# A change to a kernel

A Trainium2 kernel in raw Bass. Each change is traced through the code before it is run; then its result is given, and at the end why.

## The inputs

The reference program's inputs, by name, type and shape:

~~~text
L0_attn_x: float32 [4, 1024, 128]
L0_attn_w_q: float32 [128, 128]
L0_attn_w_k: float32 [128, 128]
L0_attn_w_v: float32 [128, 128]
L0_attn_w_o: float32 [128, 128]
L0_ffn_Wqkv: float32 [6, 128, 3072]
L0_ffn_q_scale: float32 [6, 64]
L0_ffn_k_scale: float32 [6, 64]
L0_ffn_Wo: float32 [6, 1024, 128]
L0_ffn_ln_g: float32 [6, 128]
L0_ffn_ln_b: float32 [6, 128]
L0_ffn_W1: float32 [6, 128, 682]
L0_ffn_b1: float32 [6, 682]
L0_ffn_W2: float32 [6, 341, 128]
L0_ffn_b2: float32 [6, 128]
~~~

## The kernel

This version passes the check below. Parts that the changes do not touch are left out, as marked.

~~~python
import numpy as np
import concourse.bass as bass
from concourse import mybir
from contextlib import ExitStack
F32 = mybir.dt.float32
BF16 = mybir.dt.bfloat16
ACT = mybir.ActivationFunctionType
ALU = mybir.AluOpType
AX = mybir.AxisListType
B, S, D = 4, 1024, 128
P = 128
T = S // P
CH = 512
C = S // CH
HA, DA = 16, 8
SCALE_A = 1.0 / float(np.sqrt(DA))
TERMS_Q = [0, 0, 1, 1, 0, 2]
TERMS_K = [0, 1, 0, 1, 2, 0]
SHIFT_ROW = 96
EPS = 1e-5
L, HB, DB, WIN = 6, 16, 64, 32
NP = HB // 2
SPAN = P + WIN
DI = 341
NJ = 3
DIP = NJ * P
HALF = DB
EXP_LN_SET = "natural_log_exp_and_others"
CONSTS = 4 * P + 3 * SPAN
ITEMS = 14
DVE_ITEMS = (0, 1, 2, 3, 4, 5, 6, 7, 10, 11, 12, 13)
ACT_ITEMS = (0, 2, 4, 6, 8, 9)
ND, NA = len(DVE_ITEMS), len(ACT_ITEMS)
def upto(items, n):
    return sum(i <= n for i in items)
def branch_a(nc, x, wA, cA, ident_d, causal_d, o_scr, xnt_scr, part_scr, m_scr):
    with ExitStack() as ctx:
        sb = lambda n, s, d=F32: ctx.enter_context(nc.sbuf_tensor(n, s, d))
        ps = lambda n: ctx.enter_context(nc.psum_tensor(n, [P, S], F32))
        sem = lambda n: ctx.enter_context(nc.semaphore(n))
# ... lines 41 to 46 left out
        sq = sb("a_sq", [P, T, D])
# ... lines 48 to 58 left out
        negm = sb("a_negm", [P, HA * T])
# ... lines 60 to 64 left out
        rec = sb("a_rec", [64, 2, CH])
# ... lines 66 to 81 left out
        scored, exped, masked, summed = sem("a_scored"), sem("a_exped"), sem("a_masked"), sem("a_summed")
        vh_ready, recd = sem("a_vh_ready"), sem("a_recd")
# ... lines 84 to 86 left out
        NDMA_STACK = 16 * 2 * len(TERMS_Q)
# ... lines 88 to 208 left out
        def _(act):
            with act.Fori(0, B) as b:
                act.wait_ge(ln, 1 + 7 * b + 6)
                nc.scalar.activation(std[:, :], var[:, :], ACT.Sqrt).then_inc(std_done, 1)
                nc.scalar.preload_act_table_set("exp_and_others")
                for part in range(3):
                    for side in range(2):
                        if part == 0:
                            act.wait_ge(parts_out, 1 + 32 * b)
                        act.wait_ge(rotated, 6 * b + 2 * part + side + 1)
                        nc.scalar.activation(parts[:, side, part, :], rest[:, side, :], ACT.Copy).then_inc(split, 1)
                act.wait_ge(v_proj, b + 1)
                nc.scalar.activation(v[:, :, :], banks[0][:, :].rearrange("p (t d) -> p t d", t=T), ACT.Copy).then_inc(v_ready, 1)
                with act.Fori(0, HA) as h:
                    g = b * HA + h
                    for kt in range(T):
                        act.wait_ge(scored, 8 * g + kt + 1)
                        if kt >= 4:
                            act.wait_ge(summed, 1 + 8 * g + kt - 3)
                        nc.scalar.activation(prob[:, kt % 4, :], banks[kt % 2][:, :], ACT.Exp, scale=SCALE_A).then_inc(exped, 1)
# ... lines 229 to 306 left out
def branch_b(nc, x, w_pair, w_oB, w_1, w_2, par_d, cB, cM, w_oA, xnt_scr, o_scr, out):
    with ExitStack() as ctx:
        sb = lambda n, s, d=F32: ctx.enter_context(nc.sbuf_tensor(n, s, d))
        ps = lambda n: ctx.enter_context(nc.psum_tensor(n, [P, S], F32))
        sem = lambda n: ctx.enter_context(nc.semaphore(n))
# ... lines 312 to 314 left out
        ident, pairsum, mean_w = (consts[:, i * P:(i + 1) * P] for i in range(3))
        cmask = consts[:, 3 * P:3 * P + 3 * SPAN].rearrange("p (m n) -> p m n", m=3)
        mask = sb("mask", [P, 3, 2, SPAN], BF16)
        identb = sb("identb", [P, P], BF16)
# ... lines 319 to 323 left out
        scales, par = sb("scales", [P, 4]), sb("par", [P, 9])
        xa, xb = sb("xa", [P, S + 1]), sb("xb", [P, S + 1])
        rcos, rsin, rsum = (sb(n, [P, 4, CH]) for n in ("rcos", "rsin", "rsum"))
        sq, ssq, lnss, rinv = (sb(n, [P, 4, CH]) for n in ("sq", "ssq", "lnss", "rinv"))
        qp = sb("qp", [P, 2, S + WIN])
        kk = sb("kk", [P, S])
        qpb = sb("qpb", [P, 2, S + WIN], BF16)
        kb = sb("kb", [P, WIN + S], BF16)
        negm = sb("negm", [P, T, 2])
        dm = sb("dm", [P, 2, S + WIN], BF16)
        va = sb("va", [P, T, 2, P])
        prob = sb("prob", [P, T, 2, SPAN])
        rec, ot = sb("rec", [P, CH]), sb("ot", [P, S])
        xcen, xsq, lnvar, rstd, xm, xnn = (t[:, 0:C, :].rearrange("p c n -> p (c n)")
                                           for t in (rcos, sq, lnss, rinv, rsin, rsum))
        gate, hid = sb("gate", [P, 2, CH]), sb("hid", [P, NJ, S])
        xtok, oa, yout = sb("xtok", [P, T, D]), sb("oa", [P, S]), sb("yout", [P, T, D])
        epsc = sb("epsc", [P, 2])
        pq, pS, po, py = (ps(n) for n in ("pq", "pS", "po", "py"))
        bank = lambda t, i: t[:, i * CH:(i + 1) * CH]
        const_in, base_in, woa_in = sem("const_in"), sem("base_in"), sem("woa_in")
        pool_init, dve_init = sem("pool_init"), sem("dve_init")
        wqk_in, wv_in, wo_in, ffw_in = sem("wqk_in"), sem("wv_in"), sem("wo_in"), sem("ffw_in")
        scales_in, xs_in, xtok_in, oa_in = sem("scales_in"), sem("xs_in"), sem("xtok_in"), sem("oa_in")
        table_ready = sem("table_ready")
        filled = sem("filled")
        dve_read, act_read = sem("dve_read"), sem("act_read")
        rot_sum = sem("rot_sum")
        ln_done, rinv_ready = sem("ln_done"), sem("rinv_ready")
        qk_ready = sem("qk_ready")
        bf_ready = sem("bf_ready")
        guard, negm_ready, diag_ready = sem("guard"), sem("negm_ready"), sem("diag_ready")
        scored, exped, valued = sem("scored"), sem("exped"), sem("valued")
        recd, o_ready, wo_done = sem("recd"), sem("o_ready"), sem("wo_done")
        xa_ready, xb_ready = sem("xa_ready"), sem("xb_ready")
        f_mean, f_cen, f_sq, f_var = sem("f_mean"), sem("f_cen"), sem("f_sq"), sem("f_var")
        f_ln, f_rstd, f_xm, f_xn = sem("f_ln"), sem("f_rstd"), sem("f_xm"), sem("f_xn")
        f_up, f_gate, f_hid, f_down = sem("f_up"), sem("f_gate"), sem("f_hid"), sem("f_down")
        straight, fin, fin_sum, out_saved = sem("straight"), sem("fin"), sem("fin_sum"), sem("out_saved")
        block = ctx.enter_context(nc.Block())
        proj_bank = lambda n: bank((pq, pS, po)[n % 6 // 2], n % 2)
        QK_BLOCKS = [(0, 0, 64), (1, 64, 128)]
        def units(eng, first, middle, last, before, after, batch_start, batch_end):
            with eng.Fori(0, B) as b:
                batch_start(b)
                with eng.Fori(0, L) as l:
                    f = b * L + l
                    before(b, l, f)
                    first(f, f * NP, l)
                    with eng.Fori(1, NP) as i:
                        middle(f, f * NP + i, l, i)
                    last(f, f * NP + NP, l)
                    after(b, l, f)
                batch_end(b)
        @block.sync
        def _(sp):
            for started in (out_saved,):
                sp.nop().then_inc(started, 1)
            sp.dma_start(consts[:, :], cM).then_inc(const_in, 16)
            sp.dma_start(base[:, :, :], cB).then_inc(base_in, 16)
            sp.dma_start(wo_a[:, :], w_oA).then_inc(woa_in, 16)
            with sp.Fori(0, B) as b:
                sp.wait_ge(fin, 1 + b)
                for lo, hi, off in ((0, 64, 0), (64, 128, 1)):
                    sp.dma_start(xa[lo:hi, off:off + S], xnt_scr[b, lo:hi, :]).then_inc(xs_in, 16)
                sp.dma_start(oa[:, :], o_scr[b]).then_inc(oa_in, 16)
                sp.wait_ge(fin_sum, 1 + b)
                sp.dma_start(xtok[:, :, :], x[b].rearrange("(t p) d -> p t d", p=P)).then_inc(xtok_in, 16)
                with sp.Fori(0, L) as l:
                    f = b * L + l
                    u = f * NP
                    sp.wait_ge(wo_done, 1 + u)
                    sp.dma_start(wqk[:, :], w_pair[l * NP, :, 0:4 * P]).then_inc(wqk_in, 16)
                    sp.dma_start(wv[:, :], w_pair[l * NP, :, 4 * P:5 * P]).then_inc(wv_in, 16)
                    sp.dma_start(wo[:, :], w_oB[l * NP]).then_inc(wo_in, 16)
                    sp.wait_ge(table_ready, 1 + 4 * f)
                    sp.dma_start(scales[:, :], par_d[l, :, 0:4]).then_inc(scales_in, 16)
                    sp.wait_ge(filled, 1 + ITEMS * u + 8)
                    sp.dma_start(wqk[:, :], w_pair[l * NP + 1, :, 0:4 * P]).then_inc(wqk_in, 16)
                    sp.wait_ge(xa_ready, 1 + f)
                    sp.dma_start(par[:, :], par_d[l, :, 4:13]).then_inc(ffw_in, 16)
                    sp.dma_start(w1[:, :], w_1[l]).then_inc(ffw_in, 16)
                    sp.dma_start(w2[:, :, :], w_2[l].rearrange("(j p) d -> p j d", p=P)).then_inc(ffw_in, 16)
                    with sp.Fori(1, NP - 1) as i:
                        sp.wait_ge(filled, 1 + ITEMS * (u + i - 1) + 10)
                        sp.dma_start(wv[:, :], w_pair[l * NP + i, :, 4 * P:5 * P]).then_inc(wv_in, 16)
                        sp.wait_ge(filled, 1 + ITEMS * (u + i) + 8)
                        sp.dma_start(wqk[:, :], w_pair[l * NP + i + 1, :, 0:4 * P]).then_inc(wqk_in, 16)
                        sp.wait_ge(wo_done, 1 + u + i)
                        sp.dma_start(wo[:, :], w_oB[l * NP + i]).then_inc(wo_in, 16)
                    sp.wait_ge(filled, 1 + ITEMS * (u + NP - 2) + 10)
                    sp.dma_start(wv[:, :], w_pair[l * NP + NP - 1, :, 4 * P:5 * P]).then_inc(wv_in, 16)
                    sp.wait_ge(wo_done, 1 + u + NP - 1)
                    sp.dma_start(wo[:, :], w_oB[l * NP + NP - 1]).then_inc(wo_in, 16)
                sp.wait_ge(fin_sum, 1 + b + 1)
                sp.dma_start(out[b].rearrange("(t p) d -> p t d", p=P), yout[:, :, :]).then_inc(out_saved, 16)
            sp.wait_ge(out_saved, 1 + 16 * B)
        @block.gpsimd
        def _(pool):
            for started in (qk_ready, rot_sum,):
                pool.nop().then_inc(started, 1)
            for t in (qp, qpb, dm):
                nc.gpsimd.memset(t[:, :, :], 0.0)
            nc.gpsimd.memset(kb[:, 0:WIN], 0.0)
            nc.gpsimd.memset(va[:, :, :, :], 1.0)
            nc.gpsimd.memset(onesb[:, :], 1.0)
            nc.gpsimd.memset(epsc[:, 0:1], EPS)
            nc.gpsimd.memset(epsc[:, 1:2], 12.0 * float(np.log(2.0)))
            nc.gpsimd.memset(zerob[:, :], 0.0).then_inc(pool_init, 1)
            pool.wait_ge(pool_init, 1)
            def add_rotated(u):
                for j in range(4):
                    pool.wait_ge(dve_read, 1 + ND * u + 2 * j + 2)
                    if j == 0:
                        pool.wait_ge(qk_ready, 1 + 6 * u)
                    nc.gpsimd.tensor_tensor(rsum[:, j, :], rcos[:, j, :], rsin[:, j, :], ALU.add).then_inc(rot_sum, 1)
            def diagonals(v):
                pool.wait_ge(negm_ready, T * v + T)
                pool.wait_ge(dve_init, 1)
                for h in range(2):
                    nc.gpsimd.tensor_tensor(dm[:, h, 0:S].rearrange("p (t n) -> p t n", t=T),
                                            identb[:, :].rearrange("p (o n) -> p o n", o=1).broadcast_to([P, T, P]),
                                            negm[:, :, h:h + 1].broadcast_to([P, T, P]), ALU.mult).then_inc(diag_ready, 1)
            def normalise(u, after_scores):
                for j in range(4):
                    pool.wait_ge(rinv_ready, 4 * u + j + 1)
                    if j == 0:
                        pool.wait_ge(rot_sum, 1 + 4 * u + 4)
                        if after_scores:
                            pool.wait_ge(scored, T * u)
                    c = j // 2
                    if j % 2 == 0:
                        for h, lo, hi in QK_BLOCKS:
                            pool.wait_ge(qk_ready, 1 + 6 * u + 3 * c + h)
                            nc.gpsimd.tensor_tensor(qp[lo:hi, h, c * CH:(c + 1) * CH], rsum[lo:hi, j, :],
                                                    rinv[lo:hi, j, :], ALU.mult).then_inc(qk_ready, 1)
                    else:
                        pool.wait_ge(qk_ready, 1 + 6 * u + 3 * c + 2)
                        nc.gpsimd.tensor_tensor(kk[:, c * CH:(c + 1) * CH], rsum[:, j, :], rinv[:, j, :],
                                                ALU.mult).then_inc(qk_ready, 1)
            def first(f, u, l):
                add_rotated(u)
                normalise(u, True)
            def middle(f, u, l, i):
                add_rotated(u)
                diagonals(u - 1)
                normalise(u, True)
            none = lambda b: None
            units(pool, first, middle, lambda f, u, l: diagonals(u - 1), lambda b, l, f: None, lambda b, l, f: None, none, none)
        @block.vector
        def _(dve):
            for started in (fin_sum, xa_ready, dve_read, o_ready,):
                dve.nop().then_inc(started, 1)
            dve.wait_ge(const_in, 16)
            nc.vector.memset(xa[64:128, 0:1], 0.0)
# ... lines 479 to 482 left out
            def rotate(u, start):
                if start is not None:
                    dve.wait_ge(table_ready, 1 + 4 * start + 4)
                dve.wait_ge(rot_sum, 1 + 4 * u)
                for n in range(8):
                    dve.wait_ge(filled, 1 + ITEMS * u + n + 1)
                    c, k = n // 4, n % 4
                    dst = (rcos, rsin)[k % 2][:, 2 * c + k // 2, :]
                    nc.vector.tensor_tensor(dst, proj_bank(n), table[:, k, c * CH:(c + 1) * CH],
                                            ALU.mult).then_inc(dve_read, 1)
            def maxima(v):
                for qt in range(T):
                    dve.wait_ge(guard, T * v + qt + 1)
                    nc.vector.tensor_reduce(negm[:, qt, :], bank(pS, qt % 2)[:, 0:2 * SPAN].rearrange("p (h n) -> p h n", h=2),
                                            axis=AX.X, op=ALU.max, negate=True).then_inc(negm_ready, 1)
            def divide(v):
                for half, src in ((0, pq), (1, po)):
                    dve.wait_ge(valued, 2 * v + half + 1)
                    dve.wait_ge(o_ready, 1 + 2 * v + half)
                    nc.vector.reciprocal(rec[0:64, :], src[64:128, 0:CH])
                    nc.vector.reciprocal(rec[64:128, :], src[0:64, CH:2 * CH]).then_inc(recd, 1)
                    dve.wait_ge(recd, 2 * v + half + 1)
                    cols = slice(half * CH, (half + 1) * CH)
                    nc.vector.tensor_tensor(ot[0:64, cols], src[0:64, 0:CH], rec[0:64, :], ALU.mult)
                    nc.vector.tensor_tensor(ot[64:128, cols], src[64:128, CH:2 * CH], rec[64:128, :],
                                            ALU.mult).then_inc(o_ready, 1)
            def clamp(u):
                for j in range(4):
                    dve.wait_ge(filled, 1 + ITEMS * u + 10 + j + 1)
                    nc.vector.tensor_scalar(ssq[:, j, :], bank(pq, j % 2), 1e-24, None, ALU.max).then_inc(dve_read, 1)
            def first(f, u, l):
                rotate(u, f)
                clamp(u)
            def middle(f, u, l, i):
                rotate(u, None)
                maxima(u - 1)
                divide(u - 1)
                clamp(u)
            def last(f, u, l):
                maxima(u - 1)
                divide(u - 1)
            def after(b, l, f):
                dve.wait_ge(wo_done, 1 + NP * f + NP)
                for c in range(C):
                    for lo, hi, off in ((0, 64, 0), (64, 128, 1)):
# ... lines 528 to 553 left out
            def batch_end(b):
# ... lines 555 to 561 left out
                nc.vector.tensor_tensor(yout[:, :, :], pq[:, :].rearrange("p (t d) -> p t d", t=T), xtok[:, :, :],
                                        ALU.add).then_inc(fin_sum, 1)
            units(dve, first, middle, last, lambda b, l, f: None, after, lambda b: None, batch_end)
        @block.scalar
        def _(act):
            for started in (table_ready,):
                act.nop().then_inc(started, 1)
            act.wait_ge(pool_init, 1)
            def squares(u, js):
                for j in js:
                    n = (0, 2, 4, 6)[j]
                    act.wait_ge(dve_read, 1 + ND * u + n + 1)
                    nc.scalar.activation(sq[:, j, :], proj_bank(n), ACT.Square).then_inc(act_read, 1)
            def round_qk(v):
                act.wait_ge(qk_ready, 1 + 6 * v + 6)
                nc.scalar.activation(kb[:, WIN:WIN + S], kk[:, :], ACT.Copy).then_inc(bf_ready, 1)
                nc.scalar.activation(qpb[:, :, 0:S], qp[:, :, 0:S], ACT.Copy).then_inc(bf_ready, 1)
            def exps(v):
                for kt in range(T):
                    act.wait_ge(scored, T * v + kt + 1)
                    nc.scalar.activation(prob[:, kt, :, :], bank(pS, kt % 2)[:, 0:2 * SPAN].rearrange("p (h n) -> p h n", h=2),
                                         ACT.Exp).then_inc(exped, 1)
            def values_norms(u):
                for n in range(2):
                    act.wait_ge(filled, 1 + ITEMS * u + 8 + n + 1)
                    src = bank(pq, n).rearrange("p (t h d) -> p t h d", t=4, h=2)
                    for h in range(2):
                        ins = nc.scalar.activation(va[:, 4 * n:4 * n + 4, h, h * 64:h * 64 + 64], src[:, :, h, :], ACT.Copy)
                    ins.then_inc(act_read, 1)
                for j in range(4):
                    act.wait_ge(dve_read, 1 + ND * u + 8 + j + 1)
                    nc.scalar.activation(lnss[:, j, :], ssq[:, j, :], ACT.Ln, scale=2.0 ** 24).then_inc(ln_done, 1)
                for j in range(4):
                    act.wait_ge(ln_done, 4 * u + j + 1)
                    if j == 0:
                        act.wait_ge(qk_ready, 1 + 6 * u)
                    nc.scalar.activation(rinv[:, j, :], lnss[:, j, :], ACT.Exp, scale=-0.5,
                                         bias=epsc[:, 1:2]).then_inc(rinv_ready, 1)
            def first(f, u, l):
                squares(u, range(4))
                values_norms(u)
            def middle(f, u, l, i):
                squares(u, (0, 1))
                round_qk(u - 1)
                squares(u, (2, 3))
                exps(u - 1)
                values_norms(u)
            def last(f, u, l):
                round_qk(u - 1)
                exps(u - 1)
            def after(b, l, f):
                for c in range(C):
                    act.wait_ge(f_cen, C * f + c + 1)
                    nc.scalar.activation(xsq[:, c * CH:(c + 1) * CH], xcen[:, c * CH:(c + 1) * CH], ACT.Square).then_inc(f_sq, 1)
                for c in range(C):
                    act.wait_ge(f_var, C * f + c + 1)
                    nc.scalar.activation(lnvar[:, c * CH:(c + 1) * CH], bank(pS, c), ACT.Ln, bias=epsc[:, 0:1]).then_inc(f_ln, 1)
                for c in range(C):
                    act.wait_ge(f_ln, C * f + c + 1)
                    nc.scalar.activation(rstd[:, c * CH:(c + 1) * CH], lnvar[:, c * CH:(c + 1) * CH], ACT.Exp,
                                         scale=-0.5).then_inc(f_rstd, 1)
                for c in range(C):
                    act.wait_ge(f_xm, C * f + c + 1)
                    if c == 0:
                        act.wait_ge(ffw_in, 48 * f + 48)
                    nc.scalar.activation(xnn[:, c * CH:(c + 1) * CH], xm[:, c * CH:(c + 1) * CH], ACT.Identity,
                                         scale=par[:, 0:1], bias=par[:, 1:2]).then_inc(f_xn, 1)
                for n in range(C * NJ):
                    j = n % NJ
                    act.wait_ge(f_up, C * NJ * f + n + 1)
                    nc.scalar.activation(gate[:, n % 2, :], (pq, pS)[n % 2][:, CH:2 * CH], ACT.Gelu,
                                         bias=par[:, 5 + j:6 + j]).then_inc(f_gate, 1)
            def before(b, l, f):
                nc.scalar.preload_act_table_set(EXP_LN_SET)
                act.wait_ge(base_in, 16)
                act.wait_ge(scales_in, 16 * f + 16)
                act.wait_ge(dve_read, 1 + ND * NP * f)
                for k in range(4):
                    nc.scalar.activation(table[:, k, :], base[:, k, :], ACT.Copy, scale=scales[:, k:k + 1]).then_inc(table_ready, 1)
            units(act, first, middle, last, before, after, lambda b: None, lambda b: None)
        @block.tensor
        def _(pe):
            for started in (fin, filled, wo_done,):
                pe.nop().then_inc(started, 1)
            pe.wait_ge(pool_init, 1)
            pe.wait_ge(dve_init, 1)
            pe.wait_ge(const_in, 16)
            pe.wait_ge(woa_in, 16)
            def project_qk(u):
                pe.wait_ge(wqk_in, 16 * u + 16)
                pe.wait_ge(dve_read, 1 + ND * u)
                for n in range(8):
                    if n >= 6:
                        pe.wait_ge(dve_read, 1 + ND * u + upto(DVE_ITEMS, n - 6))
                        pe.wait_ge(act_read, NA * u + upto(ACT_ITEMS, n - 6))
                    c, k = n // 4, n % 4
                    nc.tensor.matmul(proj_bank(n), wqk[:, k * P:(k + 1) * P], xa[:, c * CH:(c + 1) * CH],
                                     start=True, stop=True).then_inc(filled, 1)
            def project_v_and_norms(u, pq_free):
                pe.wait_ge(wv_in, 16 * u + 16)
                pq_free()
                for n in range(2):
                    for t in range(4):
                        tt = 4 * n + t
                        last = nc.tensor.matmul(bank(pq, n)[:, t * P:(t + 1) * P], xa[:, tt * P:(tt + 1) * P], wv[:, :],
                                                start=True, stop=True)
                    last.then_inc(filled, 1)
                for j in range(4):
                    n = 10 + j
                    pe.wait_ge(act_read, NA * u + upto(ACT_ITEMS, n - 2))
                    pe.wait_ge(dve_read, 1 + ND * u + upto(DVE_ITEMS, n - 2))
                    nc.tensor.matmul(bank(pq, j % 2), pairsum, sq[:, j, :], start=True, stop=True).then_inc(filled, 1)
            def attend(v, pq_free):
                pe.wait_ge(bf_ready, 2 * v + 2)
                pq_free()
                for qt in range(T):
                    if qt >= 2:
                        pe.wait_ge(negm_ready, T * v + qt - 1)
                    dst = bank(pS, qt % 2)
                    for h in range(2):
                        nc.tensor.matmul(dst[:, h * SPAN:(h + 1) * SPAN], qpb[:, h, qt * P:(qt + 1) * P],
                                         kb[:, qt * P:qt * P + SPAN], start=(h == 0), stop=False, skip_group_check=True)
                    nc.tensor.matmul(dst[:, 0:2 * SPAN], identb[:, :], mask[:, 2 if qt == 0 else 1, :, :],
                                     start=False, stop=True, skip_group_check=True).then_inc(guard, 1)
                def score(kt):
                    if kt < 2:
                        pe.wait_ge(negm_ready, T * v + T - 1 + kt)
                    else:
                        pe.wait_ge(exped, T * v + kt - 1)
                    dst = bank(pS, kt % 2)[:, 0:2 * SPAN]
                    nc.tensor.matmul(dst, kk[:, kt * P:(kt + 1) * P], qp[:, :, kt * P:kt * P + SPAN],
                                     start=True, stop=False)
                    nc.tensor.matmul(dst, identb[:, :], mask[:, 0, :, :], start=False, stop=False)
                    if kt == 0:
                        pe.wait_ge(diag_ready, 2 * v + 2)
                    nc.tensor.matmul(dst, onesb[:, :], dm[:, :, kt * P:kt * P + SPAN], start=False,
                                     stop=True).then_inc(scored, 1)
                def values(kt):
                    pe.wait_ge(exped, T * v + kt + 1)
                    if kt == 0:
                        pe.wait_ge(act_read, NA * v + NA)
                    if kt == 3:
                        pe.wait_ge(o_ready, 1 + 2 * v)
                    for half, dst in ((0, pq), (1, po)):
                        lo, hi = max(kt * P, half * CH), min(kt * P + SPAN, (half + 1) * CH)
# ... lines 707 to 719 left out
            def project_out(v):
                pe.wait_ge(o_ready, 1 + 2 * v + 2)
                pe.wait_ge(wo_in, 16 * v + 16)
                for c in range(C):
                    last = nc.tensor.matmul(bank(py, c), wo[:, :], ot[:, c * CH:(c + 1) * CH], start=False, stop=False,
                                            skip_group_check=True)
                last.then_inc(wo_done, 1)
            def batch_start(b):
                pass
# ... lines 729 to 736 left out
                                     stop=False, skip_group_check=True)
            def first(f, u, l):
                project_qk(u)
                project_v_and_norms(u, lambda: (pe.wait_ge(dve_read, 1 + ND * u + 8), pe.wait_ge(act_read, NA * u + 4)))
            def middle(f, u, l, i):
                v = u - 1
                project_qk(u)
                attend(v, lambda: (pe.wait_ge(dve_read, 1 + ND * u + 8), pe.wait_ge(act_read, NA * u + 4)))
                project_v_and_norms(u, lambda: pe.wait_ge(o_ready, 1 + 2 * v + 1))
                project_out(v)
            def last(f, u, l):
                attend(u - 1, lambda: pe.wait_ge(dve_read, 1 + ND * u))
                project_out(u - 1)
            def after(b, l, f):
                pe.wait_ge(xb_ready, f + 1)
                for c in range(C):
                    nc.tensor.matmul(bank(pq, c), mean_w, xb[:, c * CH:(c + 1) * CH], start=True, stop=True).then_inc(f_mean, 1)
                for c in range(C):
                    pe.wait_ge(f_sq, C * f + c + 1)
                    nc.tensor.matmul(bank(pS, c), mean_w, xsq[:, c * CH:(c + 1) * CH], start=True, stop=True).then_inc(f_var, 1)
                pe.wait_ge(f_xn, C * f + C)
                pe.wait_ge(ffw_in, 48 * f + 48)
                for n in range(C * NJ):
                    c, j = n // NJ, n % NJ
                    if n >= 2:
                        pe.wait_ge(f_hid, C * NJ * f + n - 1)
                    for k in range(2):
                        last = nc.tensor.matmul((pq, pS)[n % 2][:, k * CH:(k + 1) * CH],
                                                w1[:, k * DIP + j * P:k * DIP + (j + 1) * P],
                                                xnn[:, c * CH:(c + 1) * CH], start=True, stop=True)
                    last.then_inc(f_up, 1)
                for c in range(C):
                    pe.wait_ge(f_hid, C * NJ * f + (c + 1) * NJ)
                    for j in range(NJ):
                        last = nc.tensor.matmul(bank(py, c), w2[:, j, :], hid[:, j, c * CH:(c + 1) * CH],
                                                start=(j == 0), stop=(j == NJ - 1))
                    last.then_inc(f_down, 1)
# ... lines 774 to 784 left out
def build(nc, a, out):
    o_scr = nc.dram_tensor("o_scr", (B, D, S), F32).ap()
    xnt_scr = nc.dram_tensor("xnt_scr", (B, D, S), F32).ap()
    part_scr = nc.dram_tensor("part_scr", (2, 3, D, S), BF16).ap()
    m_scr = nc.dram_tensor("m_scr", (P, P), BF16).ap()
# ... lines 790 to 792 left out
def position_constants():
# ... lines 794 to 799 left out
    cA = np.stack([np.tile(np.cos(ang)[:, d // 2].T, (HA, 1)),
                   np.tile((np.sin(ang)[:, d // 2] * sign).T, (HA, 1))], 1).astype(f)
    half = np.arange(0, DB, 2, dtype=f)
# ... lines 803 to 811 left out
    cB = np.stack([np.tile(x.T, (2, 1)) for x in tabs], 1).astype(f)
# ... lines 813 to 816 left out
    first = np.where(n < WIN, off, by_query)
# ... lines 818 to 821 left out
def lay_out(i):
# ... lines 823 to 826 left out
    W = np.asarray(i["L0_ffn_Wqkv"]).reshape(L, D, 3, NP, 2, DB)
# ... lines 828 to 838 left out
    cols = lambda s: np.pad(s, ((0, 0), (0, DIP - DI))).reshape(L, NJ, P).transpose(0, 2, 1)
    par = c(np.concatenate([two(qs), two(qs[:, rot]), two(ks), two(ks[:, rot]),
                            np.asarray(i["L0_ffn_ln_g"])[:, :, None], np.asarray(i["L0_ffn_ln_b"])[:, :, None],
                            cols(b1[:, :DI]), cols(b1[:, DI:]), np.asarray(i["L0_ffn_b2"])[:, :, None]], 2))
    cA, cB, cM = position_constants()
    return {"x": c(np.asarray(i["L0_attn_x"])), "wA": wA, "w_oA": c(np.asarray(i["L0_attn_w_o"]).T), "w_pair": w_pair,
            "w_oB": w_oB, "w_1": w_1, "w_2": w_2, "par": par, "cA": cA, "cB": cB, "cM": cM}
def kernel(**inputs):
# ... lines 847 to 850 left out
    aps = {n: nc.dram_tensor(f"in_{n}", v.shape, mybir.dt.from_np(v.dtype), kind="ExternalInput").ap()
           for n, v in arrays.items()}
    out = nc.dram_tensor("out", (B, S, D), F32, kind="ExternalOutput").ap()
# ... lines 854 to 857 left out
~~~

## The check

Each version is built for the chip and then run in the instruction-level simulator with its race detector on. The run must end, and the outputs must be finite and agree with the reference within bounds. A version can fail by a data race, a semaphore race, a deadlock, NaN or inf, wrong values, a read of memory that it has not written, or a refusal by the build. The simulator fills memory that was never written with NaN and refuses most reads of bytes that still belong to an earlier tile. The race detector takes semaphore waits and drains, with what follows from them, as order. Queue order serves between TensorE's matmuls and transposes, except in the row-tile case below; on another engine it does not order a compute instruction's write after an earlier compute instruction's read, whatever the distance. It also counts as data races, when nothing orders them, two engines on one PSUM bank and 32-partition quadrant, reads included; two matmuls from different row tiles of one tiling mode into one bank and quadrant; and two Pool instructions in which different Q7 cores both read or both write the same 16 partitions, the cores being counted from each operand's start partition. A wait on an engine's compute instruction covers its earlier compute instructions. Most reads of SBUF or PSUM bytes last written under another tensor's name are refused, padding included.

## Change 1, to the kernel above

~~~diff
--- before.py
+++ after.py
@@ -28,8 +28,8 @@
 EXP_LN_SET = "natural_log_exp_and_others"
 CONSTS = 4 * P + 3 * SPAN
 ITEMS = 14
-DVE_ITEMS = (0, 1, 2, 3, 4, 5, 6, 7, 10, 11, 12, 13)
-ACT_ITEMS = (0, 2, 4, 6, 8, 9)
+DVE_ITEMS = (0, 1, 2, 3, 4, 5, 6, 7, 8, 9, 10, 11)
+ACT_ITEMS = (0, 2, 4, 6, 12, 13)
 ND, NA = len(DVE_ITEMS), len(ACT_ITEMS)
 def upto(items, n):
     return sum(i <= n for i in items)
@@ -333,7 +333,7 @@
         dm = sb("dm", [P, 2, S + WIN], BF16)
         va = sb("va", [P, T, 2, P])
         prob = sb("prob", [P, T, 2, SPAN])
-        rec, ot = sb("rec", [P, CH]), sb("ot", [P, S])
+        rec, lnden, ot = sb("rec", [P, 2, CH]), sb("lnden", [P, 2, CH]), sb("ot", [P, S])
         xcen, xsq, lnvar, rstd, xm, xnn = (t[:, 0:C, :].rearrange("p c n -> p (c n)")
                                            for t in (rcos, sq, lnss, rinv, rsin, rsum))
         gate, hid = sb("gate", [P, 2, CH]), sb("hid", [P, NJ, S])
@@ -353,8 +353,9 @@
         qk_ready = sem("qk_ready")
         bf_ready = sem("bf_ready")
         guard, negm_ready, diag_ready = sem("guard"), sem("negm_ready"), sem("diag_ready")
+        rec_ready, lnden_done = sem("rec_ready"), sem("lnden_done")
         scored, exped, valued = sem("scored"), sem("exped"), sem("valued")
-        recd, o_ready, wo_done = sem("recd"), sem("o_ready"), sem("wo_done")
+        o_ready, wo_done = sem("o_ready"), sem("wo_done")
         xa_ready, xb_ready = sem("xa_ready"), sem("xb_ready")
         f_mean, f_cen, f_sq, f_var = sem("f_mean"), sem("f_cen"), sem("f_sq"), sem("f_var")
         f_ln, f_rstd, f_xm, f_xn = sem("f_ln"), sem("f_rstd"), sem("f_xm"), sem("f_xn")
@@ -382,6 +383,7 @@
             sp.dma_start(consts[:, :], cM).then_inc(const_in, 16)
             sp.dma_start(base[:, :, :], cB).then_inc(base_in, 16)
             sp.dma_start(wo_a[:, :], w_oA).then_inc(woa_in, 16)
+            sp.dma_start(scales[:, :], par_d[0, :, 0:4]).then_inc(scales_in, 16)
             with sp.Fori(0, B) as b:
                 sp.wait_ge(fin, 1 + b)
                 for lo, hi, off in ((0, 64, 0), (64, 128, 1)):
@@ -396,8 +398,8 @@
                     sp.dma_start(wqk[:, :], w_pair[l * NP, :, 0:4 * P]).then_inc(wqk_in, 16)
                     sp.dma_start(wv[:, :], w_pair[l * NP, :, 4 * P:5 * P]).then_inc(wv_in, 16)
                     sp.dma_start(wo[:, :], w_oB[l * NP]).then_inc(wo_in, 16)
-                    sp.wait_ge(table_ready, 1 + 4 * f)
-                    sp.dma_start(scales[:, :], par_d[l, :, 0:4]).then_inc(scales_in, 16)
+                    sp.wait_ge(table_ready, 1 + 4 * f + 4)
+                    sp.dma_start(scales[:, :], par_d[l + 1, :, 0:4]).then_inc(scales_in, 16)
                     sp.wait_ge(filled, 1 + ITEMS * u + 8)
                     sp.dma_start(wqk[:, :], w_pair[l * NP + 1, :, 0:4 * P]).then_inc(wqk_in, 16)
                     sp.wait_ge(xa_ready, 1 + f)
@@ -405,13 +407,13 @@
                     sp.dma_start(w1[:, :], w_1[l]).then_inc(ffw_in, 16)
                     sp.dma_start(w2[:, :, :], w_2[l].rearrange("(j p) d -> p j d", p=P)).then_inc(ffw_in, 16)
                     with sp.Fori(1, NP - 1) as i:
-                        sp.wait_ge(filled, 1 + ITEMS * (u + i - 1) + 10)
+                        sp.wait_ge(filled, 1 + ITEMS * (u + i))
                         sp.dma_start(wv[:, :], w_pair[l * NP + i, :, 4 * P:5 * P]).then_inc(wv_in, 16)
                         sp.wait_ge(filled, 1 + ITEMS * (u + i) + 8)
                         sp.dma_start(wqk[:, :], w_pair[l * NP + i + 1, :, 0:4 * P]).then_inc(wqk_in, 16)
                         sp.wait_ge(wo_done, 1 + u + i)
                         sp.dma_start(wo[:, :], w_oB[l * NP + i]).then_inc(wo_in, 16)
-                    sp.wait_ge(filled, 1 + ITEMS * (u + NP - 2) + 10)
+                    sp.wait_ge(filled, 1 + ITEMS * (u + NP - 1))
                     sp.dma_start(wv[:, :], w_pair[l * NP + NP - 1, :, 4 * P:5 * P]).then_inc(wv_in, 16)
                     sp.wait_ge(wo_done, 1 + u + NP - 1)
                     sp.dma_start(wo[:, :], w_oB[l * NP + NP - 1]).then_inc(wo_in, 16)
@@ -420,7 +422,7 @@
             sp.wait_ge(out_saved, 1 + 16 * B)
         @block.gpsimd
         def _(pool):
-            for started in (qk_ready, rot_sum,):
+            for started in (rot_sum,):
                 pool.nop().then_inc(started, 1)
             for t in (qp, qpb, dm):
                 nc.gpsimd.memset(t[:, :, :], 0.0)
@@ -438,41 +440,24 @@
                         pool.wait_ge(qk_ready, 1 + 6 * u)
                     nc.gpsimd.tensor_tensor(rsum[:, j, :], rcos[:, j, :], rsin[:, j, :], ALU.add).then_inc(rot_sum, 1)
             def diagonals(v):
-                pool.wait_ge(negm_ready, T * v + T)
-                pool.wait_ge(dve_init, 1)
-                for h in range(2):
-                    nc.gpsimd.tensor_tensor(dm[:, h, 0:S].rearrange("p (t n) -> p t n", t=T),
-                                            identb[:, :].rearrange("p (o n) -> p o n", o=1).broadcast_to([P, T, P]),
-                                            negm[:, :, h:h + 1].broadcast_to([P, T, P]), ALU.mult).then_inc(diag_ready, 1)
-            def normalise(u, after_scores):
-                for j in range(4):
-                    pool.wait_ge(rinv_ready, 4 * u + j + 1)
-                    if j == 0:
-                        pool.wait_ge(rot_sum, 1 + 4 * u + 4)
-                        if after_scores:
-                            pool.wait_ge(scored, T * u)
-                    c = j // 2
-                    if j % 2 == 0:
-                        for h, lo, hi in QK_BLOCKS:
-                            pool.wait_ge(qk_ready, 1 + 6 * u + 3 * c + h)
-                            nc.gpsimd.tensor_tensor(qp[lo:hi, h, c * CH:(c + 1) * CH], rsum[lo:hi, j, :],
-                                                    rinv[lo:hi, j, :], ALU.mult).then_inc(qk_ready, 1)
-                    else:
-                        pool.wait_ge(qk_ready, 1 + 6 * u + 3 * c + 2)
-                        nc.gpsimd.tensor_tensor(kk[:, c * CH:(c + 1) * CH], rsum[:, j, :], rinv[:, j, :],
-                                                ALU.mult).then_inc(qk_ready, 1)
-            def first(f, u, l):
-                add_rotated(u)
-                normalise(u, True)
+                for part in range(2):
+                    tiles = slice(part * T // 2, (part + 1) * T // 2)
+                    pool.wait_ge(negm_ready, T * v + (part + 1) * T // 2)
+                    if part == 0:
+                        pool.wait_ge(dve_init, 1)
+                    for h in range(2):
+                        nc.gpsimd.tensor_tensor(dm[:, h, part * CH:(part + 1) * CH].rearrange("p (t n) -> p t n", n=P),
+                                                identb[:, :].rearrange("p (o n) -> p o n", o=1).broadcast_to([P, T // 2, P]),
+                                                negm[:, tiles, h:h + 1].broadcast_to([P, T // 2, P]),
+                                                ALU.mult).then_inc(diag_ready, 1)
             def middle(f, u, l, i):
                 add_rotated(u)
                 diagonals(u - 1)
-                normalise(u, True)
             none = lambda b: None
-            units(pool, first, middle, lambda f, u, l: diagonals(u - 1), lambda b, l, f: None, lambda b, l, f: None, none, none)
+            units(pool, lambda f, u, l: add_rotated(u), middle, lambda f, u, l: diagonals(u - 1), lambda b, l, f: None, lambda b, l, f: None, none, none)
         @block.vector
         def _(dve):
-            for started in (fin_sum, xa_ready, dve_read, o_ready,):
+            for started in (fin_sum, xa_ready, dve_read, o_ready, qk_ready,):
                 dve.nop().then_inc(started, 1)
             dve.wait_ge(const_in, 16)
             nc.vector.memset(xa[64:128, 0:1], 0.0)
@@ -495,32 +480,46 @@
                     dve.wait_ge(guard, T * v + qt + 1)
                     nc.vector.tensor_reduce(negm[:, qt, :], bank(pS, qt % 2)[:, 0:2 * SPAN].rearrange("p (h n) -> p h n", h=2),
                                             axis=AX.X, op=ALU.max, negate=True).then_inc(negm_ready, 1)
-            def divide(v):
-                for half, src in ((0, pq), (1, po)):
-                    dve.wait_ge(valued, 2 * v + half + 1)
-                    dve.wait_ge(o_ready, 1 + 2 * v + half)
-                    nc.vector.reciprocal(rec[0:64, :], src[64:128, 0:CH])
-                    nc.vector.reciprocal(rec[64:128, :], src[0:64, CH:2 * CH]).then_inc(recd, 1)
-                    dve.wait_ge(recd, 2 * v + half + 1)
-                    cols = slice(half * CH, (half + 1) * CH)
-                    nc.vector.tensor_tensor(ot[0:64, cols], src[0:64, 0:CH], rec[0:64, :], ALU.mult)
-                    nc.vector.tensor_tensor(ot[64:128, cols], src[64:128, CH:2 * CH], rec[64:128, :],
-                                            ALU.mult).then_inc(o_ready, 1)
+            def divide(v, half):
+                src = (pq, po)[half]
+                cols = slice(half * CH, (half + 1) * CH)
+                dve.wait_ge(rec_ready, 2 * v + half + 1)
+                nc.vector.tensor_tensor(ot[0:64, cols], src[0:64, 0:CH], rec[0:64, half, :], ALU.mult)
+                nc.vector.tensor_tensor(ot[64:128, cols], src[64:128, CH:2 * CH], rec[64:128, half, :],
+                                        ALU.mult).then_inc(o_ready, 1)
+            def normalise(u):
+                for n, j in enumerate((1, 3, 0, 2)):
+                    c = j // 2
+                    if n == 0:
+                        dve.wait_ge(rinv_ready, 4 * u + 4)
+                        dve.wait_ge(rot_sum, 1 + 4 * u + 4)
+                        dve.wait_ge(scored, 1 + T * u)
+                    if j % 2 == 0:
+                        for h, lo, hi in QK_BLOCKS:
+                            nc.vector.tensor_tensor(qp[lo:hi, h, c * CH:(c + 1) * CH], rsum[lo:hi, j, :],
+                                                    rinv[lo:hi, j, :], ALU.mult).then_inc(qk_ready, 1)
+                    else:
+                        nc.vector.tensor_tensor(kk[:, c * CH:(c + 1) * CH], rsum[:, j, :], rinv[:, j, :],
+                                                ALU.mult).then_inc(qk_ready, 1)
             def clamp(u):
                 for j in range(4):
-                    dve.wait_ge(filled, 1 + ITEMS * u + 10 + j + 1)
+                    dve.wait_ge(filled, 1 + ITEMS * u + 8 + j + 1)
                     nc.vector.tensor_scalar(ssq[:, j, :], bank(pq, j % 2), 1e-24, None, ALU.max).then_inc(dve_read, 1)
             def first(f, u, l):
                 rotate(u, f)
                 clamp(u)
+                normalise(u)
             def middle(f, u, l, i):
                 rotate(u, None)
                 maxima(u - 1)
-                divide(u - 1)
                 clamp(u)
+                divide(u - 1, 0)
+                divide(u - 1, 1)
+                normalise(u)
             def last(f, u, l):
                 maxima(u - 1)
-                divide(u - 1)
+                divide(u - 1, 0)
+                divide(u - 1, 1)
             def after(b, l, f):
                 dve.wait_ge(wo_done, 1 + NP * f + NP)
                 for c in range(C):
@@ -572,43 +571,60 @@
                     n = (0, 2, 4, 6)[j]
                     act.wait_ge(dve_read, 1 + ND * u + n + 1)
                     nc.scalar.activation(sq[:, j, :], proj_bank(n), ACT.Square).then_inc(act_read, 1)
-            def round_qk(v):
-                act.wait_ge(qk_ready, 1 + 6 * v + 6)
+            def round_qk(u):
+                act.wait_ge(qk_ready, 1 + 6 * u + 2)
                 nc.scalar.activation(kb[:, WIN:WIN + S], kk[:, :], ACT.Copy).then_inc(bf_ready, 1)
-                nc.scalar.activation(qpb[:, :, 0:S], qp[:, :, 0:S], ACT.Copy).then_inc(bf_ready, 1)
-            def exps(v):
-                for kt in range(T):
-                    act.wait_ge(scored, T * v + kt + 1)
+                act.wait_ge(qk_ready, 1 + 6 * u + 6)
+                for h, lo, hi in QK_BLOCKS:
+                    ins = nc.scalar.activation(qpb[lo:hi, h, 0:S], qp[lo:hi, h, 0:S], ACT.Copy)
+                ins.then_inc(bf_ready, 1)
+            def exps(v, kts):
+                for kt in kts:
+                    act.wait_ge(scored, 1 + T * v + kt + 1)
                     nc.scalar.activation(prob[:, kt, :, :], bank(pS, kt % 2)[:, 0:2 * SPAN].rearrange("p (h n) -> p h n", h=2),
                                          ACT.Exp).then_inc(exped, 1)
-            def values_norms(u):
-                for n in range(2):
-                    act.wait_ge(filled, 1 + ITEMS * u + 8 + n + 1)
-                    src = bank(pq, n).rearrange("p (t h d) -> p t h d", t=4, h=2)
-                    for h in range(2):
-                        ins = nc.scalar.activation(va[:, 4 * n:4 * n + 4, h, h * 64:h * 64 + 64], src[:, :, h, :], ACT.Copy)
-                    ins.then_inc(act_read, 1)
+            def invert(v, half):
+                src = (pq, po)[half]
+                act.wait_ge(valued, 2 * v + half + 1)
+                nc.scalar.activation(lnden[0:64, half, :], src[64:128, 0:CH], ACT.Ln)
+                nc.scalar.activation(lnden[64:128, half, :], src[0:64, CH:2 * CH], ACT.Ln).then_inc(lnden_done, 1)
+                act.wait_ge(lnden_done, 2 * v + half + 1)
+                nc.scalar.activation(rec[:, half, :], lnden[:, half, :], ACT.Exp, scale=-1.0).then_inc(rec_ready, 1)
+            def norms(u):
                 for j in range(4):
                     act.wait_ge(dve_read, 1 + ND * u + 8 + j + 1)
                     nc.scalar.activation(lnss[:, j, :], ssq[:, j, :], ACT.Ln, scale=2.0 ** 24).then_inc(ln_done, 1)
                 for j in range(4):
                     act.wait_ge(ln_done, 4 * u + j + 1)
-                    if j == 0:
-                        act.wait_ge(qk_ready, 1 + 6 * u)
                     nc.scalar.activation(rinv[:, j, :], lnss[:, j, :], ACT.Exp, scale=-0.5,
                                          bias=epsc[:, 1:2]).then_inc(rinv_ready, 1)
+            def take_v(u):
+                for n in range(2):
+                    act.wait_ge(filled, 1 + ITEMS * u + 12 + n + 1)
+                    src = bank(pq, n).rearrange("p (t h d) -> p t h d", t=4, h=2)
+                    for h in range(2):
+                        ins = nc.scalar.activation(va[:, 4 * n:4 * n + 4, h, h * 64:h * 64 + 64], src[:, :, h, :], ACT.Copy)
+                    ins.then_inc(act_read, 1)
             def first(f, u, l):
                 squares(u, range(4))
-                values_norms(u)
+                norms(u)
+                take_v(u)
+                round_qk(u)
             def middle(f, u, l, i):
-                squares(u, (0, 1))
-                round_qk(u - 1)
-                squares(u, (2, 3))
-                exps(u - 1)
-                values_norms(u)
+                squares(u, range(4))
+                norms(u)
+                exps(u - 1, range(6))
+                invert(u - 1, 0)
+                exps(u - 1, range(6, T))
+                invert(u - 1, 1)
+                take_v(u)
+                round_qk(u)
             def last(f, u, l):
-                round_qk(u - 1)
-                exps(u - 1)
+                next_table(f + 1)
+                exps(u - 1, range(6))
+                invert(u - 1, 0)
+                exps(u - 1, range(6, T))
+                invert(u - 1, 1)
             def after(b, l, f):
                 for c in range(C):
                     act.wait_ge(f_cen, C * f + c + 1)
@@ -633,15 +649,17 @@
                                          bias=par[:, 5 + j:6 + j]).then_inc(f_gate, 1)
             def before(b, l, f):
                 nc.scalar.preload_act_table_set(EXP_LN_SET)
+            def next_table(f):
                 act.wait_ge(base_in, 16)
                 act.wait_ge(scales_in, 16 * f + 16)
                 act.wait_ge(dve_read, 1 + ND * NP * f)
                 for k in range(4):
                     nc.scalar.activation(table[:, k, :], base[:, k, :], ACT.Copy, scale=scales[:, k:k + 1]).then_inc(table_ready, 1)
+            next_table(0)
             units(act, first, middle, last, before, after, lambda b: None, lambda b: None)
         @block.tensor
         def _(pe):
-            for started in (fin, filled, wo_done,):
+            for started in (fin, filled, wo_done, scored,):
                 pe.nop().then_inc(started, 1)
             pe.wait_ge(pool_init, 1)
             pe.wait_ge(dve_init, 1)
@@ -657,23 +675,28 @@
                     c, k = n // 4, n % 4
                     nc.tensor.matmul(proj_bank(n), wqk[:, k * P:(k + 1) * P], xa[:, c * CH:(c + 1) * CH],
                                      start=True, stop=True).then_inc(filled, 1)
-            def project_v_and_norms(u, pq_free):
+            def norms(u):
+                pe.wait_ge(dve_read, 1 + ND * u + 8)
+                pe.wait_ge(act_read, NA * u + 4)
+                for j in range(4):
+                    if j >= 2:
+                        pe.wait_ge(dve_read, 1 + ND * u + 8 + j - 1)
+                    nc.tensor.matmul(bank(pq, j % 2), pairsum, sq[:, j, :], start=True, stop=True).then_inc(filled, 1)
+            def project_v(u, v):
                 pe.wait_ge(wv_in, 16 * u + 16)
-                pq_free()
+                if v is None:
+                    pe.wait_ge(dve_read, 1 + ND * u + ND)
+                else:
+                    pe.wait_ge(o_ready, 1 + 2 * v + 1)
                 for n in range(2):
                     for t in range(4):
                         tt = 4 * n + t
                         last = nc.tensor.matmul(bank(pq, n)[:, t * P:(t + 1) * P], xa[:, tt * P:(tt + 1) * P], wv[:, :],
                                                 start=True, stop=True)
                     last.then_inc(filled, 1)
-                for j in range(4):
-                    n = 10 + j
-                    pe.wait_ge(act_read, NA * u + upto(ACT_ITEMS, n - 2))
-                    pe.wait_ge(dve_read, 1 + ND * u + upto(DVE_ITEMS, n - 2))
-                    nc.tensor.matmul(bank(pq, j % 2), pairsum, sq[:, j, :], start=True, stop=True).then_inc(filled, 1)
-            def attend(v, pq_free):
+            def maxima(v, read):
                 pe.wait_ge(bf_ready, 2 * v + 2)
-                pq_free()
+                read()
                 for qt in range(T):
                     if qt >= 2:
                         pe.wait_ge(negm_ready, T * v + qt - 1)
@@ -683,6 +706,7 @@
                                          kb[:, qt * P:qt * P + SPAN], start=(h == 0), stop=False, skip_group_check=True)
                     nc.tensor.matmul(dst[:, 0:2 * SPAN], identb[:, :], mask[:, 2 if qt == 0 else 1, :, :],
                                      start=False, stop=True, skip_group_check=True).then_inc(guard, 1)
+            def attend(v, pq_free):
                 def score(kt):
                     if kt < 2:
                         pe.wait_ge(negm_ready, T * v + T - 1 + kt)
@@ -692,14 +716,15 @@
                     nc.tensor.matmul(dst, kk[:, kt * P:(kt + 1) * P], qp[:, :, kt * P:kt * P + SPAN],
                                      start=True, stop=False)
                     nc.tensor.matmul(dst, identb[:, :], mask[:, 0, :, :], start=False, stop=False)
-                    if kt == 0:
-                        pe.wait_ge(diag_ready, 2 * v + 2)
+                    if kt in (0, 3):
+                        pe.wait_ge(diag_ready, 4 * v + (2 if kt == 0 else 4))
                     nc.tensor.matmul(dst, onesb[:, :], dm[:, :, kt * P:kt * P + SPAN], start=False,
                                      stop=True).then_inc(scored, 1)
                 def values(kt):
                     pe.wait_ge(exped, T * v + kt + 1)
                     if kt == 0:
                         pe.wait_ge(act_read, NA * v + NA)
+                        pq_free()
                     if kt == 3:
                         pe.wait_ge(o_ready, 1 + 2 * v)
                     for half, dst in ((0, pq), (1, po)):
@@ -737,16 +762,21 @@
                                      stop=False, skip_group_check=True)
             def first(f, u, l):
                 project_qk(u)
-                project_v_and_norms(u, lambda: (pe.wait_ge(dve_read, 1 + ND * u + 8), pe.wait_ge(act_read, NA * u + 4)))
+                norms(u)
+                project_v(u, None)
             def middle(f, u, l, i):
                 v = u - 1
                 project_qk(u)
-                attend(v, lambda: (pe.wait_ge(dve_read, 1 + ND * u + 8), pe.wait_ge(act_read, NA * u + 4)))
-                project_v_and_norms(u, lambda: pe.wait_ge(o_ready, 1 + 2 * v + 1))
+                maxima(v, lambda: (pe.wait_ge(dve_read, 1 + ND * u + 8), pe.wait_ge(act_read, NA * u + 4)))
+                norms(u)
+                attend(v, lambda: pe.wait_ge(dve_read, 1 + ND * u + ND))
+                project_v(u, v)
                 project_out(v)
             def last(f, u, l):
-                attend(u - 1, lambda: pe.wait_ge(dve_read, 1 + ND * u))
-                project_out(u - 1)
+                v = u - 1
+                maxima(v, lambda: pe.wait_ge(act_read, NA * v + NA))
+                attend(v, lambda: None)
+                project_out(v)
             def after(b, l, f):
                 pe.wait_ge(xb_ready, f + 1)
                 for c in range(C):
@@ -840,6 +870,7 @@
     par = c(np.concatenate([two(qs), two(qs[:, rot]), two(ks), two(ks[:, rot]),
                             np.asarray(i["L0_ffn_ln_g"])[:, :, None], np.asarray(i["L0_ffn_ln_b"])[:, :, None],
                             cols(b1[:, :DI]), cols(b1[:, DI:]), np.asarray(i["L0_ffn_b2"])[:, :, None]], 2))
+    par = c(np.concatenate([par, par[:1]], 0))
     cA, cB, cM = position_constants()
     return {"x": c(np.asarray(i["L0_attn_x"])), "wA": wA, "w_oA": c(np.asarray(i["L0_attn_w_o"]).T), "w_pair": w_pair,
             "w_oB": w_oB, "w_1": w_1, "w_2": w_2, "par": par, "cA": cA, "cB": cB, "cM": cM}
~~~

### Trace

1. The diff, hunk by hunk.
   - `DVE_ITEMS`/`ACT_ITEMS`: items 8 to 11 become the norms and 12, 13 become V. ND = 12 and NA = 6 stay.
   - Buffers: `rec` grows to [P, 2, CH]; `lnden` [P, 2, CH] is new.
   - Semaphores: `rec_ready` and `lnden_done` are new; `recd` goes.
   - sync: an early `scales` load, later loads of row `l + 1`, and new `filled` thresholds for `wv`.
   - gpsimd: `normalise` goes; `diagonals` splits in two parts (4 `diag_ready` per unit).
   - vector: `qk_ready` nop, `normalise`, `divide` reading `rec`, and `clamp` on items 8 to 11.
   - scalar: `round_qk(u)`, `invert`, `norms`, `take_v`, `next_table`.
   - tensor: `scored` nop; `norms`, `project_v`, `maxima` and `attend` are split and reordered.
   - host: `par` gains a seventh row.

2. Scales and table. `next_table(0)` waits `scales_in` 16, met by the early load. In layer f, sync waits `table_ready >= 1 + 4f + 4`, so table f has read `scales` before the next load. `last` calls `next_table(f + 1)`, waiting 16(f+1)+16: the early load plus f+1 loop loads. For f = 23 that is 400 = 16·25, and `par_d[6]` is the appended row 0. The overwrite of `table` waits `dve_read >= 1 + 96(f+1)`, which covers the rotations of all eight units. Only one `scales` load is in flight at a time. Sound.

3. Space: growth is 2 KiB for `rec` and 4 KiB for `lnden` per partition. Allocations in left-out lines prevent an exact total; the visible buffers are near 150 KiB.

4. `qk_ready` order. `normalise` issues j = 1, 3, 0, 2: two kk increments, then four qp increments. `round_qk(u)` waits `1 + 6u + 2` for kk and `1 + 6u + 6` for qp. For u = 0 that is 3 and 7, counted from the vector nop. Only vector increments now. The overwrite of kk and qp waits `scored >= 1 + 8u`, meaning all scores of unit u-1; those follow `bf_ready` of u-1, so the earlier roundings have read too. Closed.

5. Diagonals. Part 0 waits `negm_ready` 8v+4 and part 1 waits 8v+8. Score kt = 0, 1, 2 reads `dm` columns up to 2·128+160 = 416, inside part 0. kt = 3 reads to 544, and it waits `4v + 4`. The next unit's `dm` write waits negm of v+1, which follows guard, `bf_ready`, `qk_ready` and `scored` of v. Both Pool operands start at partition 0, so the cores keep their own partitions. No fault here.

6. `invert`. For half 0 it waits `valued >= 2v + 1`, writes both blocks of `lnden`, waits `lnden_done`, then writes `rec`. `divide` waits `rec_ready`. ScalarE reads PSUM legally, and Ln and Exp both belong to the preloaded set. Can `rec` be overwritten while `divide(v-1)` still reads? `project_out(v-1)` waits `o_ready >= 1 + 2(v-1) + 2` before PE reaches `attend(v)`, so `valued` of v follows those divides. Ordered. The body of `values` is partly left out, so the exact kt of each `valued` increment is not judged.

7. Could the new order deadlock? Middle u = 1, v = 0: PE runs `project_qk(1)`; vector rotates; ScalarE has finished `round_qk(0)`, giving `bf_ready` 2; PE runs `maxima(0)`, and vector reduces. PE `norms(1)` feeds `clamp(1)`, which feeds the ScalarE `norms(1)`. Then come scores, exps and `invert(0, 0)`; `divide` gives `o_ready` 2; PE `project_v(1, 0)` waits 1+0+1 = 2. `take_v(1)` comes after `invert(0, 1)`, and `project_out(0)` needs `o_ready` 3. Each wait has an earlier producer in the printed lines, except `valued`, whose increments are in the left-out part of `values`.

8. The V tile's place in pq. `project_v(u, v)` writes `bank(pq, n)` for n = 0, 1 as items 12 and 13, the last items of a unit. The reader is ScalarE: `take_v` waits `filled, 1 + ITEMS * u + 12 + n + 1`, copies `bank(pq, n)` to `va`, then does `ins.then_inc(act_read, 1)`. What writes pq next? After `first`, PE goes straight to `project_qk(1)`, whose text the diff leaves alone: `pe.wait_ge(wqk_in, 16 * u + 16)` and `pe.wait_ge(dve_read, 1 + ND * u)`. Only for n >= 6 does it wait `act_read`. Item 0 goes to `proj_bank(0)`, which is `(pq, pS, po)[0]` bank 0, and item 1 to pq bank 1.

9. Does either initial wait cover `take_v(0)`?
   - `dve_read >= 13`: the nop plus 8 rotations plus 4 clamps of unit 0. In the new order the clamps read items 8 to 11, before V. `project_v(0, None)` itself waits `1 + ND * u + ND` = 13, so this value is already reached before V is written. It says nothing about `take_v`.
   - `wqk_in >= 32`: the second load waits `filled >= 1 + 8`, then is preceded only by table and weight waits. None follows `act_read` 5 or 6.
   
   In the old layout the norm matmuls came last, and they waited `act_read` for both V copies (`upto(ACT_ITEMS, n - 2)`, 5 for n = 10 and 6 for n = 11). The clamps then followed, so `dve_read >= 1 + ND * u` carried the ScalarE order too. With the items swapped, that chain is gone.

10. Could the middle trips be covered another way? After `project_v(u, v)`, PE runs `project_out(v)`, waiting `o_ready >= 1 + 2v + 2` and `wo_in`. `o_ready` comes from `divide(v, 1)`, after `invert(v, 1)`, which ScalarE issues before `take_v(u)`. So `project_qk(u + 1)` at n = 0 still does not wait for `take_v(u)`. The first `act_read` wait there is at n = 6, `NA * u + 1`, after items 0 and 1 have been issued into pq. In unit 1 there is not even a `project_out` between.

11. Consequence. Item 0 of unit 1 starts right after the V matmuls, while ScalarE reads pq banks 0 and 1 over all quadrants. The Trainium skill's PSUM page says any two engines on one bank and quadrant at once collide, and that semaphores must guard by bank. The same page describes wrong data on the reader, so bad `va` values are a possible further effect, but the unordered pair exists on every schedule.

12. Remaining places. `last` waits `act_read >= NA * v + NA` in `maxima`, which covers `take_v(v)` before `attend` reuses pq. The middle `values` has `act_read` and `dve_read` waits before writing pq. `rinv` is overwritten only after `clamp(u)`, which vector issues after `normalise(u-1)`, and a wait there covers earlier vector instructions. `wv` reloads wait `filled >= 1 + 14(u+i)`, all V matmuls of the prior unit. `after` and `batch_end` are partly left out and not needed.

13. Weighing. Counts, table rotation, `dm` halves and slot reuse close. What remains open is `project_qk(u + 1)` writing pq banks 0 and 1 against `take_v(u)` reading them, with only `dve_read` and `wqk_in` in front. It is met first in unit 1 of the first layer and does not depend on timing. The forecast is a data race on PSUM between TensorE and ScalarE.

Verdict before the run: it fails with a data race (chance of passing: 4 in 100).

### Result

The version failed with a data race.

~~~text
PsumBankConflict: PSUM bank conflict (core 0): Activation READ(pq) and the earlier PE WRITE(pq) both use PSUM bank 0, partitions 0-31, and nothing orders them: the earlier instruction is PE instruction #4349 and engine Activation is only synchronized with PE instructions through #4344.
Prior Instruction I-2210 :  PE Matmult wait:S[dve_read]>=R[PE_tmp_2207] out=[dt.float32@pq_set:[[1024, 128], [1, 512]]] in=[dt.float32@xa_set:[[1025, 128], [1, 512]], dt.float32@wqk_set:[[512, 128], [1, 128]]] start_tensor_calc=True stop_tensor_calc=True tile_size=(128, 128) tile_position=(0, 0)  update:S[filled]++1
Current Instruction I-1814 : ACT Activation wait:S[filled]>=R[Activation_tmp_1811] out=[dt.float32@va_set:[[2048, 128], [256, 4], [1, 64]]] in=[dt.float32@pq_set:[[1024, 128], [128, 4], [1, 64]], 0, 1, 0] func=ActivationFunctionType.Copy 
~~~

## Trying a fix

Step 9 found it. PE #4349 (I-2210) is the item 0 matmul of `project_qk`; I-1814 is `take_v` copying pq bank 0 into `va`, synchronized only through PE #4344. The PE must wait for `act_read` at `NA * u` there, covering both V copies.

~~~diff
--- before.py
+++ after.py
@@ -669,4 +669,5 @@
                 pe.wait_ge(wqk_in, 16 * u + 16)
                 pe.wait_ge(dve_read, 1 + ND * u)
+                pe.wait_ge(act_read, NA * u)
                 for n in range(8):
                     if n >= 6:
~~~

Each unit adds four squares and two V copies to `act_read`, so `NA * u` counts both copies of unit u-1 and is met at once for u = 0. No deadlock is added: `take_v(u-1)` needs only V matmuls already issued and `invert(u-2, 1)`, fed by an earlier `attend`. No space or semaphore is added. The risk left is a second fault in later units, hidden so far; the printed reuse chains appear closed. Chance of passing: 88 in 100.

The patched version passed the check.

The pass confirms that the wait closes the pair and exposes no second fault; the patched version was not run on a chip. It cures the fault. It gives up overlap of `take_v(u - 1)` with items 0 to 5, though items 2 to 5 avoid pq. "needs only V matmuls already issued and `invert(u-2, 1)`" is too narrow: `norms(u-1)` precedes it in ScalarE's order as well, and for u = 1 there is no `invert(u-2, 1)`.

## Why change 1 failed

The deciding rule is one PSUM bank and quadrant, two engines, no order, from the check and the Trainium skill's PSUM page. Before the change the norm matmuls after V waited for both V copies, and the clamps read those norms, so the next unit's `dve_read` wait carried ScalarE's reads too. That page says such overlap raises an error and mostly spoils the reads, so a run on the chip could give wrong values too; no chip run is shown. Item 0 can also overwrite V before `take_v` copies it, even where the two accesses do not meet in time.

The trace in hindsight. The forecast was right. Steps 8 to 10 decided it, and they hold but for one count. Step 10's `NA * u + 1` is written with the `u` of `project_qk(u)`; for the `project_qk(u + 1)` that the step speaks of, the wait at n = 6 is `NA * (u + 1) + 1`, still after items 0 and 1. Step 6 left the exact position of the `valued` increments open because part of `values` is not printed. The patched version leaves the split `dm`, `invert` and the new table loads alone and passed the same check, so those closed points raised nothing in the simulator.

To carry over. When matmul items are reordered within a repeated unit, take the item that is now last in each PSUM bank and find which wait before the next write to that bank covers that item's readers; a counter that covered it through a later step may no longer do so.
